# A change to a kernel

A Trainium2 kernel in raw Bass. Each change is traced through the code before it is run; then its result is given, and at the end why.

## The inputs

From the reference program:

~~~python
kernel_name = 'mk_flamingo_gated_d2_seqx_r8_045f1e'
~~~

The reference program's inputs, by name, type and shape:

~~~text
x: float32 [4, 256, 256]
ctx_1024: float32 [4, 1601, 128]
g_xattn: float32 [2]
g_ffn: float32 [2]
L0_xattn_Wq: float32 [256, 256]
L0_xattn_bq: float32 [256]
L0_xattn_Wk: float32 [128, 256]
L0_xattn_bk: float32 [256]
L0_xattn_Wv: float32 [128, 256]
L0_xattn_bv: float32 [256]
L0_xattn_Wkv_dca: float32 [128, 512]
L0_xattn_bkv_dca: float32 [512]
L0_xattn_qn_w: float32 [16]
L0_xattn_qn_b: float32 [16]
L0_xattn_kn_w: float32 [16]
L0_xattn_kn_b: float32 [16]
L0_xattn_kn_dca_w: float32 [16]
L0_xattn_kn_dca_b: float32 [16]
L0_xattn_Wo: float32 [256, 256]
L0_xattn_bo: float32 [256]
L0_ffn_gate_w: float32 [256, 32]
L0_ffn_w_gate: float32 [32, 256, 96]
L0_ffn_w_up: float32 [32, 256, 96]
L0_ffn_w_down: float32 [32, 96, 256]
L1_xattn_Wq: float32 [256, 2048]
L1_xattn_Wk: float32 [128, 2048]
L1_xattn_Wv: float32 [128, 2048]
L1_xattn_Wo: float32 [2048, 256]
L1_xattn_gq: float32 [128]
L1_xattn_gk: float32 [128]
L1_ffn_Wr: float32 [64, 256]
L1_ffn_router_bias: float32 [64]
L1_ffn_affinity: float32 [64, 4]
L1_ffn_te_W1: float32 [128, 256]
L1_ffn_te_b1: float32 [128]
L1_ffn_te_W2: float32 [4, 128]
L1_ffn_te_b2: float32 [4]
L1_ffn_Wg: float32 [64, 256, 64]
L1_ffn_Wu: float32 [64, 256, 64]
L1_ffn_Wd: float32 [64, 64, 256]
L1_ffn_Sg: float32 [2, 256, 256]
L1_ffn_Su: float32 [2, 256, 256]
L1_ffn_Sd: float32 [2, 256, 256]
~~~

## The kernel

This version passes the check below. Parts that the changes do not touch are left out, as marked.

~~~python
from contextlib import ExitStack
import numpy as np
import concourse.bass as bass
from concourse import mybir
F32 = mybir.dt.float32
F32R = mybir.dt.float32r
BF16 = mybir.dt.bfloat16
ALU = mybir.AluOpType
ACT = mybir.ActivationFunctionType
AX = mybir.AxisListType.X
P = 128
B, SQ, D = 4, 256, 256
KV, C = 1601, 128
NT = B * SQ // P
KD = D // P
TB = SQ // P
KT = -(-KV // P)
HALF = 512
# ... lines 19 to 23 left out
COL0 = [P * t for t in range(KT)] + [KMAIN]
HG = 4
# ... lines 26 to 31 stand in the diff
BANK1 = [t % 3 for t in range(KT - 1)] + [3]
KSQ = 7
E1, F1, TOP1, ND = 64, 64, 4, 4
NSH = 2
# ... lines 36 to 41 left out
def primed(count):
    return count + PRIME
class Steps:
    def __init__(self, eng, sem):
        self.eng, self.sem, self.n, self.i, self.per = eng, sem, 0, None, 0
    def did(self, ins):
        ins.then_inc(self.sem, 1)
        self.n += 1
    def wait(self):
        self.eng.wait_ge(self.sem, self.n if self.i is None else self.i * self.per + self.n)
    def do(self, ins):
        self.did(ins)
        self.wait()
    def enter(self, i, per):
        self.i, self.per, self.first = i, per, self.n
    def leave(self, rounds):
        assert self.n - self.first == self.per, (self.n - self.first, self.per)
        self.n = self.first + self.per * rounds
        self.i = None
def at(base, i, per, k):
    return base + k if i is None else i * per + (base + k)
PER0 = 43
def program(nc, a, out, stages=4):
    ctx = ExitStack()
    with ctx:
        def sem(name):
            return ctx.enter_context(nc.semaphore(name))
        def sb(name, shape, dt=F32, scope=ctx):
            return scope.enter_context(nc.sbuf_tensor("s_" + name, shape, dt))
        ps = ctx.enter_context(nc.psum_tensor("ps", [P, 8, 512], F32))
# ... lines 72 to 75 left out
        ones = sb("ones", [P, 8])
# ... lines 77 to 110 left out
        rq0 = sb("rq0", [P, 3, NT * H0], scope=sa)
        on0 = sb("on0", [P, 4 * HG, D0], scope=sa)
# ... lines 113 to 128 stand in the diff
        aff1 = sb("aff1", [ND, E1], scope=sc)
        te1 = sb("te1", [P, KD, P], scope=sc)
        teb1 = sb("teb1", [P, 1], scope=sc)
        te2 = sb("te2", [P, ND], scope=sc)
        teb2 = sb("teb2", [B, ND], scope=sc)
        xm = sb("xm", [P, KD * B], scope=sc)
        h1t = sb("h1t", [P, B], scope=sc)
        td = sb("td", [B, 4, ND], scope=sc)
        tdT = sb("tdT", [ND, B, P], scope=sc)
        rl = sb("rl", [P, NT, E1 + TOPS - TOP1], scope=sc)
        rr = sb("rr", [P, NT, E1 + TOPS - TOP1], scope=sc)
        re = sb("re", [P, NT, E1], scope=sc)
        rw = sb("rw", [P, NT, E1], scope=sc)
        m8 = sb("m8", [P, NT, TOPS], scope=sc)
# ... lines 143 to 150 stand in the diff
        wds = sb("wds", [P, 2, 2, D], F32R, scope=sc)
        xT = sb("xT", [P, 2, KD, NT * P], F32R, scope=sc)
        sg = sb("sg", [P, HALF], scope=sc)
        hh = sb("hh", [P, HALF], scope=sc)
        hw = sb("hw", [P, 2, HALF], scope=sc)
        hs = sb("hs", [P, 2, 2, HALF], F32R, scope=sc)
        sc.close()
# ... lines 158 to 175 left out
        wkv1 = sb("wkv1", [P, H1 * (C + D)], scope=sw)
        sw.close()
# ... lines 178 to 183 stand in the diff
            "x_loaded gates_loaded w0_loaded small0_loaded ctxT0_loaded "
            "router_loaded w1_loaded ctx1_loaded0 ctx1_loaded1 stored "
            "consts_made ident_made dve_steps act_steps pool_steps tanh_made "
            "ln_var ln_std ln_done ln_turned xnT_act xnT_dve "
            "q0_made q0_read q0_var q0_std qst_ready bound_sq bound_root bound0_ready "
            "qn_ready w0_centered q0_squared q0_scale misc_made misc_read k_squared k_sq_read k_var k_std k_normed "
            "hi_ready kst_ready vc_ready vg_ready scores0 probs0 pv0 o0_read "
# ... lines 191 to 197 stand in the diff
            "scores1 probs1 pv1 summed o1_read den_made den_read y1_made y1_added").split()}
        s = type("Sems", (), S)
        xf = a["x"].rearrange("b s d -> (b s) d").rearrange("(t p) d -> p t d", p=P)
        of = out.rearrange("b s d -> (b s) d").rearrange("(t p) d -> p t d", p=P)
        def act_turn(act, k):
            act.wait_ge(s.ln_var, k + 1)
            nc.scalar.activation(lnr[:], lnv[:], ACT.Sqrt).then_inc(s.ln_std, 1)
            for j in range(2):
                act.wait_ge(s.ln_turned, 16 * k + 8 * j + 4)
                nc.scalar.copy(xnT[:, 0, j * HALF:(j + 1) * HALF], ps[:, 2 * j, :]).then_inc(s.xnT_act, 1)
        def act_split(act, k):
# ... lines 209 to 223 stand in the diff
            return qq1[:, part, :].rearrange("p (h t n) -> p h t n", t=TB, n=P)[:, 4 * j:4 * j + 4, t, :]
        def rk_col(t, hp, j, r):
            return rk1[0:r, t, bass.ds(hp * 2 + j, 1)]
# ... lines 227 to 235 left out
        def pe_zero(pe):
            for j in range(4):
# ... lines 238 to 244 stand in the diff
                pe.wait_ge(s.w_split, loaded)
            for g in range(2):
# ... lines 247 to 271 stand in the diff
        MISC = [0, KT0 + 9, KT0 + 18, KT0 + 27]
        MISCB = KT0 + 36
        def misc(b, st, k, last=False):
            return b * MISCB + (MISC0 + MISC[st] + k - (KT0 if last and st else 0))
        def parts(ap):
            return ap.unsqueeze(2).to_broadcast([P, ap.shape[1], 2, D0])
# ... lines 278 to 280 left out
        def store(sp):
            halves = 2 if stages == 4 else 1
            n = NT // halves
            for half in range(halves):
                sp.wait_ge(s.x_updated, stages + half)
                sp.dma_start(of[:, half * n:(half + 1) * n, :], x[:, half * n:(half + 1) * n, :]).then_inc(s.stored, 16)
            sp.wait_ge(s.stored, 16 * halves)
        @block.sync
        def _(sp):
            for name in PRIMED:
                sp.sem_inc(S[name], PRIME)
            sp.dma_start(x[:], xf).then_inc(s.x_loaded, 16)
            for dst, src in ((wkv0[:], a["Wkv0"]), (wdca0[:], a["Wdca0"]), (bkv0[:], a["bkv0"]),
                             (wq0[:], a["L0_xattn_Wq"].rearrange("(k p) n -> p k n", p=P)), (bq0[:], a["bq0"])):
                sp.dma_start(dst, src).then_inc(s.w0_loaded, 16)
            sp.dma_start(ctxT0[:], a["ctxT"][0]).then_inc(s.ctxT0_loaded, 16)
            for dst, src in ((knwb[:], a["knwb"]), (qnw[:], a["qnw"]), (bnd[:], a["bnd"]), (bo0[:], a["bo0"]),
                             (wo0[:], a["L0_xattn_Wo"].rearrange("(k p) n -> p k n", p=P))):
                sp.dma_start(dst, src).then_inc(s.small0_loaded, 16)
            sp.dma_start(tg[:], a["gates"]).then_inc(s.gates_loaded, 16)
# ... lines 301 to 316 stand in the diff
                                 (rb1[:], a["rb1"]), (aff1[:], a["affT"]),
                                 (te1[:], a["te_W1T"].rearrange("(k p) n -> p k n", p=P)),
                                 (teb1[:], a["teb1"]), (te2[:], a["te_W2T"]), (teb2[:], a["teb2"])):
                    sp.dma_start(dst, src).then_inc(s.router_loaded, 16)
            if stages < 2:
# ... lines 322 to 338 stand in the diff
                if b == 0:
                    sp.wait_ge(s.wk_lo, 1)
                else:
                    sp.wait_ge(s.q1_turned, 4 * TB * b)
                sp.dma_start(stage[:, 0:KV], a["ctxT"][b]).then_inc(s.ctx1_loaded0, 16)
                st = stage[:, KV:].rearrange("p (t c) -> p t c", c=C)
                sp.dma_start(st[:, 0:KT - 1, :],
                             a["ctx_1024"][b, 0:P * (KT - 1), :].rearrange("(t p) c -> p t c", p=P)).then_inc(s.ctx1_loaded1, 16)
                sp.dma_start(st[0:ROWS1[-1], KT - 1, :], a["ctx_1024"][b, P * (KT - 1):KV, :]).then_inc(s.ctx1_loaded1, 16)
            if stages < 4:
                return store(sp)
            sp.wait_ge(s.x_updated, 3)
# ... lines 351 to 358 stand in the diff
                    n = slice(j * F1, (j + 1) * F1)
# ... lines 360 to 370 stand in the diff
            me = Steps(pool, s.pool_steps)
            g_ = nc.gpsimd
            me.do(g_.memset(ident[:], 0.0))
            g_.affine_select(out=ident[:], in_=ident[:], compare_op=ALU.not_equal, fill=1.0, base=0,
                             pattern=[[-1, P]], channel_multiplier=1).then_inc(s.ident_made, 1)
            me.did(g_.memset(ones[:], 1.0))
            me.do(g_.memset(vg[:], 1.0))
            for j in range(2):
                for t in (KT0 - 2, KT0 - 1):
                    me.did(g_.affine_select(out=vg[:, j, t], in_=vg[:, j, t], compare_op=ALU.is_gt, fill=0.0, base=ROWS0[t],
                                            pattern=[[0, HG], [0, 2 * D0]], channel_multiplier=-1))
# ... lines 382 to 385 left out
            def keys_hi(g, normed, kst_free):
# ... lines 387 to 393 left out
                g_.tensor_tensor(flat, flat, knwb[:, 1, :], ALU.add).then_inc(s.hi_ready, 1)
            def values_group(g, slot, pv, copied):
# ... lines 396 to 398 left out
                g_.tensor_tensor(vg[:, slot, :, :, 0:D0], vc[:, g], unit(vc[:, g]), ALU.mult).then_inc(s.vg_ready, 1)
            def take_values(g, read):
                pool.wait_ge(s.misc_read, primed(read))
                g_.tensor_tensor(vc[:, g], vx[:, g], unit(vx[:, g]), ALU.mult).then_inc(s.vc_ready, 1)
# ... lines 403 to 411 left out
            g_.tensor_tensor(q3, q3, qnw[:, 1, :].unsqueeze(1).to_broadcast([P, NT - TB, D]), ALU.add).then_inc(s.qn_ready, 1)
# ... lines 413 to 423 left out
            with pool.Fori(0, B - 1) as b:
# ... lines 425 to 427 left out
                me.leave(B - 1)
# ... lines 429 to 478 stand in the diff
            pool.wait_ge(s.wk_hi, 1)
            g_.tensor_tensor(wk1[:, 1, :], stage[:, 0:H1 * D1], wk1[:, 0, :].bitcast(F32), ALU.subtract).then_inc(s.wk_lo, 1)
            me.do(g_.memset(rk1[:], 1.0))
            g_.memset(acc1[:], 0.0).then_inc(s.sums_zeroed, 1)
            for tt in range(NT):
                pool.wait_ge(s.q1_scale, tt + 1)
# ... lines 485 to 499 stand in the diff
            act.wait_ge(s.gates_loaded, 16)
# ... lines 501 to 542 left out
            for j in range(4):
                nc.scalar.copy(xnT[:, j // 2, (j % 2) * HALF:(j % 2 + 1) * HALF], ps[:, j, :]).then_inc(s.cxT_act, 1)
            if stages < 2:
                return
            act_turn(act, 1)
# ... lines 548 to 555 stand in the diff
            act.wait_ge(s.w1_loaded, 16 * 7)
            nc.scalar.copy(wk1[:, 0, :], stage[:, 0:H1 * D1]).then_inc(s.wk_hi, 1)
            for b in range(B):
                act.wait_ge(s.ctx1_loaded0, 16 * (b + 1))
                act.wait_ge(s.scores1, primed(KT * 8 * b))
                nc.scalar.copy(ctxT1[:, 0, 0:KV], stage[:, 0:KV]).then_inc(s.ctxT_hi, 1)
# ... lines 562 to 564 left out
                nc.scalar.copy(ctx1[:, 0:KT - 1, :], st[:, 0:KT - 1, :]).then_inc(s.ctx_kept, 1)
                nc.scalar.copy(ctx1[0:ROWS1[-1], KT - 1, :], st[0:ROWS1[-1], KT - 1, :]).then_inc(s.ctx_kept, 1)
                def take_queries(tt, j):
# ... lines 568 to 572 left out
                    nc.scalar.copy(q1[:, 4 * j:4 * j + 4, :].rearrange("p h d -> p (h d)"), ps[:, 4 + j, :]).then_inc(s.q1_read, 1)
# ... lines 574 to 577 left out
                for q, u, n in key_tiles(b):
# ... lines 579 to 587 left out
                    if q % 2 == 1 and 4 <= u < 8:
                        j = u - 4
                        act.wait_ge(s.qq_made, 4 * tt + j + 1)
                        nc.scalar.copy(qq_out(0, j, q // 2), ps[:, 4 + j, :].rearrange("p (h n) -> p h n", h=4)).then_inc(s.qq_hi, 1)
# ... lines 592 to 597 left out
                nc.scalar.activation(rq1[0:1, 1, 0:1], ones[0:1, 0:1], ACT.Exp).then_inc(s.act_steps, 1)
                with act.Fori(0, H1 // 2) as hp:
                    k = KT * 8 * b
                    for t in range(KT):
                        act.wait_ge(s.scores1, primed(at(k, hp, KT, t + 1)))
                        act.wait_ge(s.pv1, primed(at(k, hp, KT, t - 2 if t >= 3 else t - 3)))
                        act.wait_ge(s.summed, primed(at(k, hp, KT, t - 2 if t >= 3 else t - 3)))
# ... lines 605 to 615 left out
            act.wait_ge(s.tl_shifted, 1)
# ... lines 617 to 626 stand in the diff
            pe.wait_ge(s.w0_centered, 1)
            def bank_free(m):
                pe.wait_ge(s.misc_read, primed(m - 1))
            def project(t, m, par, loaded):
                if t == 0:
                    pe.wait_ge(s.ctxT0_loaded, loaded)
# ... lines 633 to 745 left out
            pe.wait_ge(s.consts_made, 3)
            for t in range(NT):
                nc.tensor.matmul(ps[:, 7, t * E0:(t + 1) * E0], tri[:], selb[:, t, :], start=True, stop=False)
                ins = nc.tensor.matmul(ps[:, 7, t * E0:(t + 1) * E0], onesb[:], pre[:, t, :], start=False, stop=True)
            ins.then_inc(s.pos_made, 1)
            pe.wait_ge(s.w_ready, 1)
            for t in range(NT):
# ... lines 753 to 778 stand in the diff
            pe.wait_ge(s.w1_loaded, 16 * 7)
# ... lines 780 to 792 left out
            for b in range(B):
# ... lines 794 to 809 left out
                for q, u, n in key_tiles(b):
# ... lines 811 to 828 left out
                    product(ps[0:ROWS1[u], n % 4, :], ctx_cols(u),
                            lambda part: wk1[:, part, q * 512:(q + 1) * 512]).then_inc(s.k1_made, 1)
# ... lines 831 to 834 left out
                def scores1(hp, t):
                    if t < KT - 1:
                        pe.wait_ge(s.probs1, primed(hp * KT + (k0 + (t - 2 if t >= 3 else t - 3))))
                    product(ps[0:ROWS1[t], BANK1[t], :], ctx_cols(t),
                            lambda part: qq1[:, part, bass.ds(hp * (2 * SQ), 2 * SQ)]).then_inc(s.scores1, 1)
# ... lines 840 to 882 left out
            for t in range(NT):
                for k in range(KD):
                    nc.tensor.matmul(ps[:, 7, t * E1:(t + 1) * E1], xnT[:, k, t * P:(t + 1) * P], wr1[:, k, :],
                                     start=k == 0, stop=False)
                ins = nc.tensor.matmul(ps[:, 7, t * E1:(t + 1) * E1], tdT[:, t // TB, :], aff1[:], start=False, stop=True)
            ins.then_inc(s.logits_made, 1)
            pe.wait_ge(s.w_ready, 2)
            for t in range(NT):
# ... lines 891 to 926 stand in the diff
            me = Steps(dve, s.dve_steps)
            def statistics(tiles):
                for t in tiles:
                    me.did(v.bn_stats(bn[:, t, :], x[:, t, :]))
                me.wait()
                for t in tiles:
                    me.did(v.bn_aggr(mv[:, t, :], bn[:, t, :]))
            def norm(k):
# ... lines 935 to 938 left out
                for t in range(NT):
                    v.tensor_scalar(xn[:, t, :], x[:, t, :], mv[:, t, 0:1], lnv[:, t:t + 1],
                                    ALU.subtract, ALU.mult).then_inc(s.ln_done, 1)
                for j in range(2):
                    dve.wait_ge(s.ln_turned, 16 * k + 8 * (j + 1))
                    v.tensor_copy(xnT[:, 1, j * HALF:(j + 1) * HALF], ps[:, 2 * j + 1, :]).then_inc(s.xnT_dve, 1)
# ... lines 945 to 1001 left out
            def normed_keys(g, free):
                if free is not None:
                    dve.wait_ge(s.hi_ready, free)
                v.tensor_tensor(kgroup(kc, g), kgroup(kx, g), bc(s1[:, g * KT0 * HG:(g + 1) * KT0 * HG], D0),
                                ALU.mult).then_inc(s.k_normed, 1)
            def stack_queries(tile, g):
# ... lines 1008 to 1011 left out
                v.tensor_tensor(qst[:, 1, :, 1::2, :].bitcast(F32R), parts(qhead(tile, 1, g)), qst[:, 1, :, 0::2, :],
                                ALU.subtract).then_inc(s.qst_ready, 1)
            def qhead(tile, t, g):
                return qn[:, bass.ds(tile + t, 1), g * HG:(g + 1) * HG, :].rearrange("p t h d -> p (t h) d")
            def read_queries(slot, m, par, free):
                if free is not None:
                    dve.wait_ge(s.scores0, primed(free))
                dve.wait_ge(s.misc_made, m + 1)
                src = ps[:, 6 + par, :].rearrange("p (a n) -> p a n", a=2)
                me.did(v.tensor_copy(qg[0:64, slot, :, 0, :], src[0:64]))
                v.tensor_copy(qg[64:P, slot, :, 1, :], src[64:P]).then_inc(s.misc_read, 1)
            def keys_lo(g, ready):
                dve.wait_ge(s.hi_ready, ready)
                v.tensor_tensor(kst[:, :, 2:4, :].bitcast(F32R), parts(kgroup(kc, g)),
                                kst[:, :, 0:2, :], ALU.subtract).then_inc(s.kst_ready, 1)
# ... lines 1027 to 1041 left out
            def take_queries(j):
                dve.wait_ge(s.q0_made, j + 1)
                v.tensor_tensor(qn[:, 2 * j:2 * j + 2, :, :].rearrange("p t h d -> p t (h d)"),
                                ps[:, 4 + j, :].rearrange("p (t n) -> p t n", t=2),
                                bq0[:].unsqueeze(1).to_broadcast([P, 2, D]), ALU.add).then_inc(s.q0_read, 1)
# ... lines 1047 to 1119 left out
            def update(src, gate, half, last):
                xs = x[:, half * 4:half * 4 + 4, :].rearrange("p t n -> p (t n)")
                ins = v.scalar_tensor_tensor(out=xs, in0=src, scalar=tg[:, gate:gate + 1], in1=xs, op0=ALU.mult, op1=ALU.add)
                if last:
                    ins.then_inc(s.x_updated, 1)
                    dve.wait_ge(s.x_updated, last)
# ... lines 1126 to 1128 left out
            for half in range(2):
                update(ks[:, half * 4 * D:(half + 1) * 4 * D], 0, half, half)
            if stages < 2:
                return
            def shifted(E, k):
                dve.wait_ge(s.logits_made, k)
                lg = ps[:, 7, 0:NT * E].rearrange("p (t e) -> p t e", t=NT)
                me.do(v.tensor_copy(rr[:, :, 0:E], lg))
# ... lines 1137 to 1162 stand in the diff
            for t in range(NT):
                me.did(v.max(m8[:, t, :], re[:, t, 0:E0]))
            me.wait()
            for t in range(NT):
                me.did(v.match_replace(rr[:, t, 0:E0], m8[:, t, :], re[:, t, 0:E0], -1.0))
# ... lines 1168 to 1176 left out
            me.do(v.tensor_tensor(rw[:, :, 0:E0], rw[:, :, 0:E0], bc(rsm[:, 2, :], E0), ALU.mult))
            dve.wait_ge(s.pos_made, 1)
# ... lines 1179 to 1189 stand in the diff
            norm(2)
            dve.wait_ge(s.w1_loaded, 16 * 7)
# ... lines 1192 to 1200 left out
            for b in range(B):
# ... lines 1202 to 1208 left out
                v.tensor_tensor(ctxT1[:, 1, 0:KV], stage[:, 0:KV], ctxT1[:, 0, 0:KV].bitcast(F32), ALU.subtract).then_inc(s.ctxT_lo, 1)
                for q, u, n in key_tiles(b):
# ... lines 1211 to 1227 left out
                    if q % 2 == 1 and 5 <= u < 9:
                        j = u - 5
                        dve.wait_ge(s.qq_hi, 4 * tt + j + 1)
                        v.tensor_tensor(qq_out(1, j, q // 2), ps[:, 4 + j, :].rearrange("p (h n) -> p h n", h=4),
                                        qq_out(0, j, q // 2).bitcast(F32), ALU.subtract).then_inc(s.qq_read, 1)
# ... lines 1233 to 1236 left out
                with dve.Fori(0, H1 // 2) as hp:
                    me.enter(hp, 3)
                    k0 = KT * 8 * b
                    for t in range(KT):
                        r = ROWS1[t]
                        pt = p1[:, BANK1[t], :, :].rearrange("p a n -> p (a n)")
                        dve.wait_ge(s.probs1, primed(at(k0, hp, KT, t + 1)))
                        if t == 0:
                            dve.wait_ge(s.den_made, primed(at(8 * b, hp, 1, 0)))
                            v.tensor_copy(dsum[:], pt).then_inc(s.summed, 1)
                        else:
                            dve.wait_ge(s.summed, primed(at(k0, hp, KT, t)))
                            v.tensor_tensor(dsum[0:r, :], dsum[0:r, :], pt[0:r, :], ALU.add).then_inc(s.summed, 1)
                    dve.wait_ge(s.pv1, primed(at(k0, hp, KT, KT)))
                    v.tensor_copy(oT1[:], ps[:, 4, :]).then_inc(s.o1_read, 1)
                    dve.wait_ge(s.den_made, primed(at(8 * b, hp, 1, 1)))
                    v.reciprocal(rd1[:], ps[:, 7, 0:4]).then_inc(s.den_read, 1)
                    dve.wait_ge(s.den_read, primed(at(8 * b, hp, 1, 1)))
                    dve.wait_ge(s.y1_made, at(8 * b, hp, 1, 1))
# ... lines 1256 to 1266 left out
                    dve.wait_ge(s.y1_added, primed(at(8 * b, hp, 1, 1)))
# ... lines 1268 to 1280 left out
            v.tensor_scalar(td[:, 0, :], td[:, 1, :], td[:, 2, 0:1], None, ALU.subtract).then_inc(s.tl_shifted, 1)
# ... lines 1282 to 1295 left out
            for t in range(NT):
                me.did(v.match_replace(rr[:, t, :], m8[:, t, :], rl[:, t, :], FAR))
            me.wait()
            me.do(v.tensor_scalar(rr[:, :, 0:E1], rr[:, :, 0:E1], 0.5 * FAR, None, ALU.is_gt))
            me.do(v.tensor_tensor(rw[:], re[:], rr[:, :, 0:E1], ALU.mult))
            me.do(v.tensor_reduce(rsm[:, 1, :], rw[:], AX, ALU.add))
            me.do(v.scalar_tensor_tensor(out=rsm[:, 2, :], in0=rsm[:, 3, :], scalar=1e-8, in1=rsm[:, 1, :],
# ... lines 1303 to 1316 stand in the diff
def _layout(i):
    import numpy as np
    def rows(v, n=128):
        return np.ascontiguousarray(np.broadcast_to(v, (n,) + v.shape))
# ... lines 1321 to 1365 left out
~~~

## The check

Each version is built for the chip and then run in the instruction-level simulator with its race detector on. The run must end, and the outputs must be finite and agree with the reference within bounds. A version can fail by a data race, a semaphore race, a deadlock, NaN or inf, wrong values, a read of memory that it has not written, or a refusal by the build. The simulator fills memory that was never written with NaN and refuses most reads of bytes that still belong to an earlier tile. The race detector takes semaphore waits and drains, with what follows from them, as order. Queue order serves between TensorE's matmuls and transposes, except in the row-tile case below; on another engine it does not order a compute instruction's write after an earlier compute instruction's read, whatever the distance. It also counts as data races, when nothing orders them, two engines on one PSUM bank and 32-partition quadrant, reads included; two matmuls from different row tiles of one tiling mode into one bank and quadrant; and two Pool instructions in which different Q7 cores both read or both write the same 16 partitions, the cores being counted from each operand's start partition. A wait on an engine's compute instruction covers its earlier compute instructions. Most reads of SBUF or PSUM bytes last written under another tensor's name are refused, padding included.

## Change 1, to the kernel above

~~~diff
--- before.py
+++ after.py
@@ -26,6 +26,8 @@
 NG = H0 // HG
 SCALE0 = D0 ** -0.5
 E0, I0, TOP0 = 32, 96, 8
+U0 = E0 * I0 // P
+PIECES0 = (((0, 0, 96, 0), (1, 0, 32, 96)), ((1, 32, 64, 0), (2, 0, 64, 64)), ((2, 64, 32, 0), (3, 0, 96, 32)))
 CAP = 2 * (B * SQ * TOP0 // E0)
 H1, D1 = 16, 128
 ROWS1 = [P] * (KT - 1) + [KV - P * (KT - 1)]
@@ -113,16 +115,12 @@
         sa.close()
         tri = sb("tri", [P, P], BF16)
         onesb = sb("onesb", [P, P], BF16)
-        sel1 = sb("sel1", [P, E1, F1], BF16)
-        wT1a = sb("wT1a", [P, NT * P], BF16)
-        wT1b = sb("wT1b", [P, NT * P], BF16)
         g1 = sb("g1", [P, 4])
         g1r = sb("g1r", [P, 3, D1])
         zb = sb("zb", [P, HALF], BF16)
-        ones512 = sb("ones512", [1, NT * P], BF16)
         sc = ExitStack()
-        sel0 = sb("sel0", [3 * E0, E0, I0], BF16, scope=sc)
-        wT0 = sb("wT0", [3 * E0, NT * P], BF16, scope=sc)
+        wtf = sb("wtf", [E1, NT * P], scope=sc)
+        wB = sb("wB", [P, 2, NT * P], scope=sc)
         gatew = sb("gatew", [P, KD, E0], scope=sc)
         wr1 = sb("wr1", [P, KD, E1], scope=sc)
         rb1 = sb("rb1", [P, E1], scope=sc)
@@ -143,8 +141,6 @@
         rsm = sb("rsm", [P, 6, NT], scope=sc)
         selb = sb("selb", [P, NT, E0], BF16, scope=sc)
         pre = sb("pre", [P, NT, E0], BF16, scope=sc)
-        mid0 = sb("mid0", [E1, NT * P], BF16, scope=sc)
-        rem1 = sb("rem1", [E1, NT * P], scope=sc)
         wgu = sb("wgu", [P, 2, 2, KD, P], scope=sc)
         wd = sb("wd", [P, 2, D], scope=sc)
         wgus = sb("wgus", [P, 2, 2, 2, KD, P], F32R, scope=sc)
@@ -178,6 +174,8 @@
         qq1 = sb("qq1", [P, 2, H1 * SQ], F32R, scope=se)
         se.close()
         acc1 = xn
+        w0s = nc.dram_tensor("w0s", (E0, NT * P), F32, kind="Internal").ap()
+        w1s = nc.dram_tensor("w1s", (E1, NT * P), F32, kind="Internal").ap()
         wvT1 = wkv1[:, 0:H1 * C].rearrange("p (h c) -> p h c", h=H1)
         wo1 = wkv1[:, H1 * C:].rearrange("p (h n) -> p h n", h=H1)
         S = {n: sem(n) for n in (
@@ -191,7 +189,7 @@
             "ctx_made cx_turned cxT_act y0_made x_updated "
             "logits_made r_shifted r_exp sel_ready pos_made w_ready w_turned wT_ready "
             "xm_ready te_made te_gelu tl_made tl_shifted tl_exp td_ready td_turned tdT_ready "
-            "g_made u_made w_made silu_made h1_made h_made hs_hi hs_lo down_done wslot0 wslot1 w_split xT_hi xT_lo "
+            "g_made u_made silu_made h1_made h_made hs_hi hs_lo down_done wslot0 wslot1 bslot0 bslot1 wT_stored w_split xT_hi xT_lo "
             "m1_made m1_read bound1_ready "
             "k1_made k1_squared k1_reduced k1_var k1_std rk1_ready sums_zeroed q1_scale wk_hi wk_lo ctxT_hi ctxT_lo ctx_kept "
             "q1_made q1_read q1_var q1_std q1_normed q1_turned q1T_ready qq_made qq_hi qq_read "
@@ -209,15 +207,19 @@
             for j in range(KD):
                 act.wait_ge(s.xnT_dve if j else s.xnT_act, 2 * (k + 1))
                 nc.scalar.copy(xT[:, 0, j, :], xnT[:, j, :]).then_inc(s.xT_hi, 1)
-        def act_ffn(act, u0, i, units, rows):
+        def act_ffn(act, u0, i, units, q0):
             for j in range(units):
-                u = at(u0, i, 4, j)
                 act.wait_ge(s.g_made, at(u0, i, 4, j + 1))
-                act.wait_ge(s.h1_made, primed(u))
-                nc.scalar.activation(sg[0:rows, :], ps[0:rows, 4, :], ACT.Silu).then_inc(s.silu_made, 1)
+                if q0 is None:
+                    act.wait_ge(s.h_made, primed(at(u0, i, 4, j)))
+                else:
+                    act.wait_ge(s.h1_made, primed(at(q0, i, 4, j)))
+                    if i is None or j == 0:
+                        act.wait_ge(s.h_made, primed(u0))
+                nc.scalar.activation(sg[:], ps[:, 4, :], ACT.Silu).then_inc(s.silu_made, 1)
                 act.wait_ge(s.h_made, primed(at(u0, i, 4, j + 1)))
-                act.wait_ge(s.down_done, primed(at(u0 + (2 if u0 >= 2 * E0 else 1), i, 4, j - 1)))
-                nc.scalar.copy(hs[0:rows, j % 2, 0, :], hw[0:rows, j % 2, :]).then_inc(s.hs_hi, 1)
+                act.wait_ge(s.down_done, primed(at(u0 + (2 if u0 >= 2 * U0 else 1), i, 4, j - 1)))
+                nc.scalar.copy(hs[:, j % 2, 0, :], hw[:, j % 2, :]).then_inc(s.hs_hi, 1)
         def key_tiles(b):
             return [(q, u, (4 * b + q) * KT + u) for q in range(4) for u in range(KT)]
         def qq_out(part, j, t):
@@ -238,7 +240,7 @@
                 ins = nc.tensor.matmul(ps[:, j, :], zb[:, 0:P], zb[:], start=True, stop=False, skip_group_check=True)
             ins.then_inc(s.down_done, 1)
         PRODUCT = ((0, 0), (0, 1), (1, 0))
-        def pe_up(pe, u0, i, j, rows, weight, loaded):
+        def pe_up(pe, u0, i, j, loaded):
             slot, half = j // 2 % 2, j % 2
             n = slice(half * HALF, (half + 1) * HALF)
             if half == 0:
@@ -247,25 +249,20 @@
                 if g == 0:
                     pe.wait_ge(s.silu_made, at(u0, i, 4, j))
                 else:
-                    pe.wait_ge(s.h1_made, primed(at(u0, i, 4, j)))
+                    pe.wait_ge(s.h_made, primed(at(u0, i, 4, j)))
                 ops = [(k, w, x_) for k in range(KD) for w, x_ in PRODUCT]
                 for c, (k, w, x_) in enumerate(ops):
-                    ins = nc.tensor.matmul(ps[0:rows, 4 + g, :], wgus[:, slot, w, g, k, 0:rows], xT[:, x_, k, n],
+                    ins = nc.tensor.matmul(ps[:, 4 + g, :], wgus[:, slot, w, g, k, :], xT[:, x_, k, n],
                                            start=c == 0, stop=c == len(ops) - 1)
                 ins.then_inc(s.u_made if g else s.g_made, 1)
-            pe.wait_ge(s.h_made, primed(at(u0, i, 4, j)))
-            parts = weight(i, j)
-            for k, (sel, wt) in enumerate(parts):
-                ins = nc.tensor.matmul(ps[0:rows, 6, :], sel, wt[:, n], start=k == 0, stop=k == len(parts) - 1)
-            ins.then_inc(s.w_made, 1)
-        def pe_down(pe, u0, i, j, rows):
+        def pe_down(pe, u0, i, j):
             slot, half = j // 2 % 2, j % 2
             pe.wait_ge(s.hs_lo, primed(at(u0, i, 4, j + 1)))
             for t in range(4):
                 tt = half * 4 + t
                 for h, w in PRODUCT:
                     ins = nc.tensor.matmul(ps[:, tt // 2, (tt % 2) * D:(tt % 2 + 1) * D],
-                                           hs[0:rows, j % 2, h, t * P:(t + 1) * P], wds[0:rows, slot, w, :],
+                                           hs[:, j % 2, h, t * P:(t + 1) * P], wds[:, slot, w, :],
                                            start=False, stop=False, skip_group_check=True)
             ins.then_inc(s.down_done, 1)
         MISC0 = KT0 + 1 + 7
@@ -301,16 +298,26 @@
             for b in range(1, B):
                 sp.wait_ge(s.misc_made, KT0 if b == 1 else misc(b - 2, 0, 1 + KT0))
                 sp.dma_start(ctxT0[:], a["ctxT"][b]).then_inc(s.ctxT0_loaded, 16)
-            def weights(slot, split, g_src, u_src, d_src, rows):
+            def unit0(i, m, split):
+                slot, w = m % 2, s.wslot1 if m % 2 else s.wslot0
                 if split is not None:
                     sp.wait_ge(s.w_split, split)
-                w = s.wslot1 if slot else s.wslot0
-                cols = slice(0, rows)
-                for j, src in enumerate((g_src, u_src)):
-                    sp.dma_start(wgu[:, slot, j, :, cols], src.rearrange("(k p) n -> p k n", p=P)).then_inc(w, 16)
-                sp.dma_start(wd[cols, slot, :], d_src).then_inc(w, 16)
-            def expert0(e, slot, split):
-                weights(slot, split, a["L0_ffn_w_gate"][e], a["L0_ffn_w_up"][e], a["L0_ffn_w_down"][e], I0)
+                for de, c, n, r in PIECES0[m % 3]:
+                    e = i * 8 + (m // 3 * 4 + de)
+                    for j, name in enumerate(("L0_ffn_w_gate", "L0_ffn_w_up")):
+                        sp.dma_start(wgu[:, slot, j, :, r:r + n], a[name][e][:, c:c + n].rearrange("(k p) n -> p k n", p=P)).then_inc(w, 16)
+                    sp.dma_start(wd[r:r + n, slot, :], a["L0_ffn_w_down"][e][c:c + n, :]).then_inc(w, 16)
+            def shares0(i, m, free):
+                slot, w = m % 2, s.bslot1 if m % 2 else s.bslot0
+                if free is not None:
+                    sp.wait_ge(s.h1_made, primed(free))
+                for de, c, n, r in PIECES0[m % 3]:
+                    e = i * 8 + (m // 3 * 4 + de)
+                    sp.dma_start(wB[r:r + n, slot, :], w0s[bass.ds(e, 1), :].to_broadcast([n, NT * P])).then_inc(w, 16)
+            def store_shares(dst, E, k):
+                sp.wait_ge(s.wT_ready, k)
+                sp.dma_start(dst, wtf[0:E, :]).then_inc(s.wT_stored, 16)
+                sp.wait_ge(s.wT_stored, 16 * k)
             def load_router():
                 for dst, src in ((gatew[:], a["L0_ffn_gate_w"].rearrange("(k p) n -> p k n", p=P)),
                                  (wr1[:], a["WrT"].rearrange("(k p) n -> p k n", p=P)),
@@ -322,17 +329,25 @@
                 return store(sp)
             sp.wait_ge(s.x_updated, 1)
             load_router()
-            expert0(0, 0, None)
-            expert0(1, 1, None)
+            unit0(0, 0, None)
+            unit0(0, 1, None)
             for dst, src in ((stage[:, 0:H1 * D1], a["L1_xattn_Wk"]), (wvT1, a["WvT1"]),
                              (wo1, a["L1_xattn_Wo"].rearrange("(h d) n -> d h n", d=D1)),
                              (wkT1[:], a["WkT1"]),
                              (wq1[:], a["L1_xattn_Wq"].rearrange("(k p) n -> p k n", p=P)),
                              (g1[:, 0:2], a["g1"]), (g1r[:, 0:2, :], a["g1r"])):
                 sp.dma_start(dst, src).then_inc(s.w1_loaded, 16)
-            with sp.Fori(1, E0 // 2) as i:
-                for slot in range(2):
-                    expert0(i * 2 + slot, slot, i * 2 + (slot - 1))
+            store_shares(w0s, E0, 1)
+            shares0(0, 0, None)
+            shares0(0, 1, None)
+            with sp.Fori(0, U0 // 6 - 1) as i:
+                for m in range(2, 8):
+                    unit0(i, m, i * 6 + (m - 1))
+                    shares0(i, m, i * 12 + (2 * m - 2))
+            for m in range(2, 6):
+                i = U0 // 6 - 1
+                unit0(i, m, i * 6 + m - 1)
+                shares0(i, m, i * 12 + 2 * m - 2)
             if stages < 3:
                 return store(sp)
             for b in range(B):
@@ -351,8 +366,13 @@
             load_router()
             def shared(j, slot, split):
                 i, cols = j // 2, slice(j % 2 * P, (j % 2 + 1) * P)
-                weights(slot, split, a["L1_ffn_Sg"][i, :, cols], a["L1_ffn_Su"][i, :, cols], a["L1_ffn_Sd"][i, cols, :], P)
-            def pair1(e, slot, split):
+                if split is not None:
+                    sp.wait_ge(s.w_split, split)
+                w = s.wslot1 if slot else s.wslot0
+                for k, src in enumerate((a["L1_ffn_Sg"][i, :, cols], a["L1_ffn_Su"][i, :, cols])):
+                    sp.dma_start(wgu[:, slot, k, :, :], src.rearrange("(k p) n -> p k n", p=P)).then_inc(w, 16)
+                sp.dma_start(wd[:, slot, :], a["L1_ffn_Sd"][i, cols, :]).then_inc(w, 16)
+            def pair1(e, slot, split, free):
                 sp.wait_ge(s.w_split, split)
                 w = s.wslot1 if slot else s.wslot0
                 for j in range(2):
@@ -360,11 +380,18 @@
                     for k, name in enumerate(("L1_ffn_Wg", "L1_ffn_Wu")):
                         sp.dma_start(wgu[:, slot, k, :, n], a[name][e * 2 + j].rearrange("(k p) n -> p k n", p=P)).then_inc(w, 16)
                     sp.dma_start(wd[n, slot, :], a["L1_ffn_Wd"][e * 2 + j]).then_inc(w, 16)
+                w = s.bslot1 if slot else s.bslot0
+                sp.wait_ge(s.h1_made, primed(free))
+                for j in range(2):
+                    sp.dma_start(wB[j * F1:(j + 1) * F1, slot, :], w1s[bass.ds(e * 2 + j, 1), :].to_broadcast([F1, NT * P])).then_inc(w, 16)
             for j in range(2 * NSH):
-                shared(j, j % 2, None if j < 2 else E0 + j - 1)
-            with sp.Fori(0, E1 // 4) as i:
+                shared(j, j % 2, None if j < 2 else U0 + j - 1)
+            store_shares(w1s, E1, 2)
+            for r in range(2):
+                pair1(r, r, U0 + 2 * NSH + r - 1, 2 * U0)
+            with sp.Fori(1, E1 // 4) as i:
                 for slot in range(2):
-                    pair1(i * 2 + slot, slot, i * 2 + (E0 + 2 * NSH + slot - 1))
+                    pair1(i * 2 + slot, slot, i * 2 + (U0 + 2 * NSH + slot - 1), i * 4 + (2 * U0 + 2 * slot - 2))
             store(sp)
         @block.gpsimd
         def _(pool):
@@ -429,50 +456,36 @@
             for st in range(NG):
                 step(B - 1, st, True)
             pool.wait_ge(s.x_updated, 1)
-            me.did(g_.memset(tri[:], 1.0))
-            me.do(g_.memset(sel0[:], 0.0))
+            me.do(g_.memset(tri[:], 1.0))
             g_.affine_select(out=tri[:], in_=tri[:], compare_op=ALU.is_gt, fill=0.0, base=0,
                              pattern=[[1, P]], channel_multiplier=-1).then_inc(s.consts_made, 1)
             g_.memset(onesb[:], 1.0).then_inc(s.consts_made, 1)
             g_.memset(zb[:], 0.0).then_inc(s.consts_made, 1)
-            for j in range(3):
-                me.do(g_.affine_select(out=sel0[:], in_=sel0[:], compare_op=ALU.not_equal, fill=1.0, base=-j * E0,
-                                       pattern=[[-1, E0], [0, I0]], channel_multiplier=1))
-            g_.memset(ones512[:], 1.0).then_inc(s.consts_made, 1)
-            def tables1():
-                g_.memset(wT1b[:], 0.0).then_inc(s.consts_made, 1)
-                me.do(g_.memset(sel1[:], 0.0))
-                for j in range(2):
-                    me.do(g_.affine_select(out=sel1[:], in_=sel1[:], compare_op=ALU.not_equal, fill=1.0, base=-j * E1,
-                                           pattern=[[-1, E1], [0, F1]], channel_multiplier=1))
-                g_.memset(ones512[0:1, 0:1], 1.0).then_inc(s.consts_made, 1)
             def stream_rest(k):
                 pool.wait_ge(s.xT_hi, KD * k)
                 g_.tensor_tensor(xT[:, 1], xnT[:], xT[:, 0].bitcast(F32), ALU.subtract).then_inc(s.xT_lo, 1)
-            def split_weights(slot, loaded, free, rows):
+            def split_weights(slot, loaded, free):
                 pool.wait_ge(s.wslot1 if slot else s.wslot0, loaded)
                 if free is not None:
                     pool.wait_ge(s.down_done, primed(free))
-                cols = slice(0, rows)
-                gu = wgu[:, slot].rearrange("p g k n -> p (g k) n")[:, :, cols]
-                gus = [wgus[:, slot, part].rearrange("p g k n -> p (g k) n")[:, :, cols] for part in range(2)]
-                d, ds = wd[cols, slot, :], [wds[cols, slot, part, :] for part in range(2)]
+                gu = wgu[:, slot].rearrange("p g k n -> p (g k) n")
+                gus = [wgus[:, slot, part].rearrange("p g k n -> p (g k) n") for part in range(2)]
+                d, ds = wd[:, slot, :], [wds[:, slot, part, :] for part in range(2)]
                 me.did(g_.tensor_tensor(gus[0], gu, ones[:, 0:1].unsqueeze(2).to_broadcast(list(gu.shape)), ALU.mult))
-                me.do(g_.tensor_tensor(ds[0], d, ones[cols, 0:1].to_broadcast(list(d.shape)), ALU.mult))
+                me.do(g_.tensor_tensor(ds[0], d, ones[:, 0:1].to_broadcast(list(d.shape)), ALU.mult))
                 me.did(g_.tensor_tensor(gus[1], gu, gus[0].bitcast(F32), ALU.subtract))
                 g_.tensor_tensor(ds[1], d, ds[0].bitcast(F32), ALU.subtract).then_inc(s.w_split, 1)
             if stages < 2:
                 return
             for e in range(2):
-                split_weights(e, 48, None, I0)
+                split_weights(e, 96, None)
                 if e == 0:
                     stream_rest(1)
-            with pool.Fori(1, E0 // 2) as i:
+            with pool.Fori(1, U0 // 2) as i:
                 me.enter(i - 1, 6)
                 for slot in range(2):
-                    split_weights(slot, i * 48 + 48, i * 4 + (2 * slot - 1), I0)
-                me.leave(E0 // 2 - 1)
-            tables1()
+                    split_weights(slot, i * 96 + 96, i * 4 + (2 * slot - 1))
+                me.leave(U0 // 2 - 1)
             if stages < 3:
                 return
             pool.wait_ge(s.ln_turned, 48)
@@ -485,15 +498,15 @@
                 g_.tensor_tensor(q1, q1, rq1[:, 1, :].unsqueeze(2).to_broadcast([P, H1, D1]), ALU.mult).then_inc(s.q1_normed, 1)
             if stages < 4:
                 return
-            base, m0 = 48 * E0 // 2, 2 + 2 * E0
+            base, m0 = 96 * U0 // 2, 2 + 2 * U0
             for j in range(2 * NSH):
-                split_weights(j % 2, base + 48 * (j // 2 + 1), None if j < 2 else m0 + 2 * (j - 1), P)
+                split_weights(j % 2, base + 48 * (j // 2 + 1), None if j < 2 else m0 + 2 * (j - 1))
                 if j == 0:
                     stream_rest(2)
             with pool.Fori(0, E1 // 4) as i:
                 me.enter(i, 6)
                 for slot in range(2):
-                    split_weights(slot, i * 96 + (base + 96 + 96), i * 4 + (m0 + 2 * (2 * NSH + slot - 1)), P)
+                    split_weights(slot, i * 96 + (base + 96 + 96), i * 4 + (m0 + 2 * (2 * NSH + slot - 1)))
                 me.leave(E1 // 4)
         @block.scalar
         def _(act):
@@ -548,8 +561,8 @@
             act_split(act, 1)
             act.wait_ge(s.r_shifted, 1)
             nc.scalar.activation(re[:, :, 0:E0], rl[:, :, 0:E0], ACT.Exp).then_inc(s.r_exp, 1)
-            with act.Fori(0, E0 // 2) as i:
-                act_ffn(act, 0, i, 4, I0)
+            with act.Fori(0, U0 // 2) as i:
+                act_ffn(act, 0, i, 4, 0)
             if stages < 3:
                 return
             act_turn(act, 2)
@@ -617,10 +630,10 @@
             nc.scalar.activation(td[:, 1, :], td[:, 0, :], ACT.Exp).then_inc(s.tl_exp, 1)
             act.wait_ge(s.r_shifted, 2)
             nc.scalar.activation(re[:], rl[:, :, 0:E1], ACT.Exp).then_inc(s.r_exp, 1)
-            u0 = 2 * E0
-            act_ffn(act, u0, None, 8, P)
+            u0 = 2 * U0
+            act_ffn(act, u0, None, 8, None)
             with act.Fori(0, E1 // 4) as i:
-                act_ffn(act, u0 + 8, i, 4, P)
+                act_ffn(act, u0 + 8, i, 4, u0)
         @block.tensor
         def _(pe):
             pe.wait_ge(s.ident_made, 1)
@@ -753,26 +766,22 @@
                 ins = nc.tensor.transpose(ps[0:E0, 4 + t // 4, (t % 4) * P:(t % 4 + 1) * P], rw[:, t, 0:E0], ident[:])
             ins.then_inc(s.w_turned, 1)
             pe.wait_ge(s.wT_ready, 1)
-            pe.wait_ge(s.consts_made, 4)
             pe_zero(pe)
-            def weight0(i, j):
-                e = i * 2 + j // 2
-                return [(sel0[:, bass.ds(e, 1), :].rearrange("p e n -> p (e n)"), wT0)]
             pe.wait_ge(s.xT_lo, 1)
-            pe_up(pe, 0, 0, 0, I0, weight0, 1)
-            last = E0 // 2 - 1
+            pe_up(pe, 0, 0, 0, 1)
+            last = U0 // 2 - 1
             with pe.Fori(0, last) as i:
                 for j in range(4):
                     if j < 3:
-                        pe_up(pe, 0, i, j + 1, I0, weight0, i * 2 + ((j + 1) // 2 + 1))
+                        pe_up(pe, 0, i, j + 1, i * 2 + ((j + 1) // 2 + 1))
                     else:
                         i1 = i + 1
-                        pe_up(pe, 0, i1, 0, I0, weight0, i1 * 2 + 1)
-                    pe_down(pe, 0, i, j, I0)
+                        pe_up(pe, 0, i1, 0, i1 * 2 + 1)
+                    pe_down(pe, 0, i, j)
             for j in range(4):
                 if j < 3:
-                    pe_up(pe, 4 * last, None, j + 1, I0, lambda _, jj: weight0(last, jj), 2 * last + (j + 1) // 2 + 1)
-                pe_down(pe, 4 * last, None, j, I0)
+                    pe_up(pe, 4 * last, None, j + 1, 2 * last + (j + 1) // 2 + 1)
+                pe_down(pe, 4 * last, None, j)
             if stages < 3:
                 return
             pe_turn(pe, 2)
@@ -891,36 +900,29 @@
                 ins = nc.tensor.transpose(ps[0:E1, 4 + t // 4, (t % 4) * P:(t % 4 + 1) * P], rw[:, t, :], ident[:])
             ins.then_inc(s.w_turned, 1)
             pe.wait_ge(s.wT_ready, 2)
-            pe.wait_ge(s.consts_made, 6)
             pe_zero(pe)
-            u0 = 2 * E0
-            def weight_one(i, j):
-                return [(onesb[0:1, :], ones512)]
-            def weight1(i, j):
-                e = i * 4 + j // 2 * 2
-                sel = sel1[:].rearrange("p e n -> p (e n)")[:, bass.ds(e * F1, 2 * F1)]
-                return [(sel, wT1a), (sel, wT1b)]
+            u0, first = 2 * U0, U0 + 2 * NSH
             pe.wait_ge(s.xT_lo, 2)
-            pe_up(pe, u0, None, 0, P, weight_one, E0 + 1)
+            pe_up(pe, u0, None, 0, U0 + 1)
             for j in range(8):
                 if j < 7:
-                    pe_up(pe, u0, None, j + 1, P, weight_one, E0 + (j + 1) // 2 + 1)
+                    pe_up(pe, u0, None, j + 1, U0 + (j + 1) // 2 + 1)
                 else:
-                    pe_up(pe, u0 + 8, None, 0, P, lambda i, jj: weight1(0, jj), E0 + 2 * NSH + 1)
-                pe_down(pe, u0, None, j, P)
+                    pe_up(pe, u0 + 8, None, 0, first + 1)
+                pe_down(pe, u0, None, j)
             last = E1 // 4 - 1
             with pe.Fori(0, last) as i:
                 for j in range(4):
                     if j < 3:
-                        pe_up(pe, u0 + 8, i, j + 1, P, weight1, i * 2 + (E0 + 2 * NSH + (j + 1) // 2 + 1))
+                        pe_up(pe, u0 + 8, i, j + 1, i * 2 + (first + (j + 1) // 2 + 1))
                     else:
                         i1 = i + 1
-                        pe_up(pe, u0 + 8, i1, 0, P, weight1, i1 * 2 + (E0 + 2 * NSH + 1))
-                    pe_down(pe, u0 + 8, i, j, P)
+                        pe_up(pe, u0 + 8, i1, 0, i1 * 2 + (first + 1))
+                    pe_down(pe, u0 + 8, i, j)
             for j in range(4):
                 if j < 3:
-                    pe_up(pe, u0 + 8 + 4 * last, None, j + 1, P, lambda _, jj: weight1(last, jj), 2 * last + (E0 + 2 * NSH + (j + 1) // 2 + 1))
-                pe_down(pe, u0 + 8 + 4 * last, None, j, P)
+                    pe_up(pe, u0 + 8 + 4 * last, None, j + 1, 2 * last + (first + (j + 1) // 2 + 1))
+                pe_down(pe, u0 + 8 + 4 * last, None, j)
         @block.vector
         def _(dve):
             v = nc.vector
@@ -1137,26 +1139,26 @@
                 me.do(v.tensor_reduce(rsm[:, 0, :], rr[:, :, 0:E], AX, ALU.max))
                 v.tensor_tensor(rl[:, :, 0:E], rr[:, :, 0:E], bc(rsm[:, 0, :], E), ALU.subtract).then_inc(s.r_shifted, 1)
                 dve.wait_ge(s.r_exp, k)
-            def weights_parts(E, dsts, k):
+            def keep_shares(E, k):
                 dve.wait_ge(s.w_turned, k)
-                wt = ps[0:E, 4:6, :].rearrange("p a n -> p (a n)")
-                me.do(v.tensor_copy(dsts[0], wt))
-                me.do(v.tensor_tensor(rem1[0:E, :], wt, dsts[0], ALU.subtract))
-                me.did(v.tensor_copy(dsts[1], rem1[0:E, :]))
-                me.do(v.tensor_copy(mid0[0:E, :], rem1[0:E, :]))
-                v.tensor_tensor(dsts[2], rem1[0:E, :], mid0[0:E, :], ALU.subtract).then_inc(s.wT_ready, 1)
-            def ffn(u0, i, units, rows):
+                v.tensor_copy(wtf[0:E, :], ps[0:E, 4:6, :].rearrange("p a n -> p (a n)")).then_inc(s.wT_ready, 1)
+            def ffn(u0, i, units, q0):
                 for j in range(units):
-                    dve.wait_ge(s.silu_made, at(u0, i, 4, j + 1))
+                    n = slice((j % 2) * HALF, (j % 2 + 1) * HALF)
+                    if q0 is not None:
+                        dve.wait_ge(s.silu_made, at(u0, i, 4, j + 1))
+                        if j % 2 == 0:
+                            dve.wait_ge(s.bslot1 if j // 2 else s.bslot0, at(16 * q0, i, 32, 0) + 32)
+                        dve.wait_ge(s.h_made, primed(at(u0, i, 4, j)))
+                        v.tensor_tensor(hh[:], sg[:], wB[:, j // 2, n], ALU.mult).then_inc(s.h1_made, 1)
+                        dve.wait_ge(s.h1_made, primed(at(q0, i, 4, j + 1)))
+                    else:
+                        dve.wait_ge(s.silu_made, at(u0, i, 4, j + 1))
                     dve.wait_ge(s.u_made, at(u0, i, 4, j + 1))
-                    dve.wait_ge(s.h_made, primed(at(u0, i, 4, j)))
-                    v.tensor_tensor(hh[0:rows, :], sg[0:rows, :], ps[0:rows, 5, :], ALU.mult).then_inc(s.h1_made, 1)
-                    dve.wait_ge(s.h1_made, primed(at(u0, i, 4, j + 1)))
-                    dve.wait_ge(s.w_made, at(u0, i, 4, j + 1))
-                    dve.wait_ge(s.down_done, primed(at(u0 + (2 if u0 >= 2 * E0 else 1), i, 4, j - 1)))
-                    v.tensor_tensor(hw[0:rows, j % 2, :], hh[0:rows, :], ps[0:rows, 6, :], ALU.mult).then_inc(s.h_made, 1)
+                    dve.wait_ge(s.down_done, primed(at(u0 + (2 if u0 >= 2 * U0 else 1), i, 4, j - 1)))
+                    v.tensor_tensor(hw[:, j % 2, :], sg[:] if q0 is None else hh[:], ps[:, 5, :], ALU.mult).then_inc(s.h_made, 1)
                     dve.wait_ge(s.hs_hi, primed(at(u0, i, 4, j + 1)))
-                    v.tensor_tensor(hs[0:rows, j % 2, 1, :], hw[0:rows, j % 2, :], hs[0:rows, j % 2, 0, :].bitcast(F32),
+                    v.tensor_tensor(hs[:, j % 2, 1, :], hw[:, j % 2, :], hs[:, j % 2, 0, :].bitcast(F32),
                                     ALU.subtract).then_inc(s.hs_lo, 1)
             norm(1)
             shifted(E0, 1)
@@ -1179,11 +1181,11 @@
             wf = rw[:, :, 0:E0]
             v.scalar_tensor_tensor(out=wf, in0=ps[:, 7, 0:NT * E0].rearrange("p (t e) -> p t e", t=NT), scalar=float(CAP),
                                    in1=wf, op0=ALU.is_lt, op1=ALU.mult).then_inc(s.w_ready, 1)
-            weights_parts(E0, [wT0[0:E0, :], wT0[E0:2 * E0, :], wT0[2 * E0:3 * E0, :]], 1)
-            with dve.Fori(0, E0 // 2) as i:
-                ffn(0, i, 4, I0)
+            keep_shares(E0, 1)
+            with dve.Fori(0, U0 // 2) as i:
+                ffn(0, i, 4, 0)
             for half in range(2):
-                dve.wait_ge(s.down_done, primed(2 * E0 + half))
+                dve.wait_ge(s.down_done, primed(2 * U0 + half))
                 update(ps[:, 2 * half:2 * half + 2, :].rearrange("p a n -> p (a n)"), 2, half, 2 * half)
             if stages < 3:
                 return
@@ -1303,14 +1305,13 @@
                                          op0=ALU.mult, op1=ALU.add))
             me.do(v.reciprocal(rsm[:, 4, :], rsm[:, 2, :]))
             v.tensor_tensor(rw[:], rw[:], bc(rsm[:, 4, :], E1), ALU.mult).then_inc(s.w_ready, 1)
-            dve.wait_ge(s.consts_made, 6)
-            weights_parts(E1, [wT1a[0:E1, :], wT1a[E1:2 * E1, :], wT1b[0:E1, :]], 2)
-            u0 = 2 * E0
-            ffn(u0, None, 8, P)
+            keep_shares(E1, 2)
+            u0 = 2 * U0
+            ffn(u0, None, 8, None)
             with dve.Fori(0, E1 // 4) as i:
-                ffn(u0 + 8, i, 4, P)
+                ffn(u0 + 8, i, 4, u0)
             for half in range(2):
-                dve.wait_ge(s.down_done, primed(2 + 2 * E0 + 8 + E1 - 1 + half))
+                dve.wait_ge(s.down_done, primed(2 + 2 * U0 + 8 + E1 - 1 + half))
                 xs = x[:, half * 4:half * 4 + 4, :].rearrange("p t n -> p (t n)")
                 v.scalar_tensor_tensor(out=xs, in0=ps[:, 2 * half:2 * half + 2, :].rearrange("p a n -> p (a n)"), scalar=tg[:, 3:4],
                                        in1=xs, op0=ALU.mult, op1=ALU.add).then_inc(s.x_updated, 1)
~~~

### Trace

1. Hunks in diff order.
- Constants: U0 = 32·96/128 = 24 units; PIECES0 gives two expert pieces per unit.
- SBUF: sel0, sel1, wT0, wT1a, wT1b, ones512, mid0, rem1 removed; wtf [64,1024] and wB [128,2,1024] added in scope sc.
- DRAM: w0s and w1s added.
- Semaphores: w_made removed; bslot0, bslot1, wT_stored added.
- act_ffn, pe_up, pe_down: full 128 rows, new waits, bank 6 product dropped.
- SP: unit0, shares0, store_shares, pair1 with a `free` argument.
- Pool: tables removed, split counts 96 per slot.
- ACT, PE, DVE: loops over U0, new keep_shares and ffn.

2. Do the pieces cover the experts? m%3=0: expert 0 columns 0..95 at rows 0..95, expert 1 columns 0..31 at rows 96..127. m%3=1: expert 1 columns 32..95, expert 2 columns 0..63. m%3=2: expert 2 columns 64..95, expert 3 all 96. Every unit fills 128 rows. SP issues m=0,1, then i=0,1,2 with m=2..7 (units 2..19), then i=3 with m=2..5 (units 20..23). At i=2, m=7 (unit 19), e = 16+8+1 = 25 and 26; unit 19 = 3·6+1, so experts 24+1 and 24+2. These match.

3. wslot counts in layer 0: six DMAs per unit give 96. Pool waits 96, then `i * 96 + 96`; at i=11 it waits 1152 = 12·96. unit0 for unit g waits w_split ≥ g-1, so unit g-2 has been split before its slot is refilled. The layer 1 base is `96 * U0 // 2` = 1152, which agrees.

4. Shares in layer 0. `v.tensor_copy(wtf[0:E, :], ...)` increments wT_ready. SP waits for it, stores to w0s, and waits `wT_stored, 16 * k` before any wB load, so the DRAM read follows a landed write; the Trainium skill's DMA page asks for exactly that completion wait. wB is fully written: pieces 96+32, 64+64, 32+96. shares0 for unit g waits h1_made ≥ 2g-2, which is both halves of unit g-2, so the slot's readers are done. Closed.

5. DVE wait on the shares in layer 0: `at(16 * q0, i, 32, 0) + 32` with q0=0 gives 32(i+1). shares0 adds two DMAs of 16 = 32 per unit, and one unit per slot falls in each trip. First trip 32, middle trip i=5 gives 192, last trip i=11 gives 384. Each slot receives 12·32 = 384. Agrees.

6. Order around sg, hh, hw and hs. ACT's write of sg for half k waits h1_made primed(k), so product k-1 has read sg. DVE's write of hh waits h_made primed(k), so hh's previous reader is done. hw's write waits down_done at k; one increment comes from pe_zero, so downs 0..k-2 are complete, and each had waited hs_lo, which covers DVE's own read of that hw slot. ACT's read of hw was awaited through hs_hi two halves earlier. hs is guarded by the same down_done wait. No race.

7. PSUM: bank 4 is written after silu_made k; bank 5 after h_made primed(k), which follows DVE's read of it. Bank 6 is unused here. The turned shares sit in banks 4 and 5, and PE waits wT_ready 1 before pe_up. Closed.

8. Removed consts_made increments: Pool now gives three (tri, onesb, zb). The former waits for 4 and 6 are deleted on PE and DVE, leaving `consts_made, 3`. No printed wait is stranded.

9. Engine legality: the wB product has two full-partition SBUF inputs starting in the same quadrant; the second product takes one PSUM input. Pool touches SBUF only. The new tables need 12 KiB per partition while over 20 KiB are removed, so space does not grow.

10. Layer 1 shared units: ffn(48, None, 8, None) uses no wB and no h1_made. DVE does sg times bank 5; ACT waits h_made primed(48+j). Weights: shared gives 3·16 = 48 per unit, and Pool waits 1152+48 and 1152+96. Shared j=2 waits w_split 25, j=3 waits 26. The eight halves finish with h_made at 56.

11. Layer 1 routed units. `ffn(u0 + 8, i, 4, u0)` has q0 = 48. h1_made targets: 48+4i+j+1; h1_made ends layer 0 at 48 and the shared units add none, so the count agrees. SP's first pairs wait h1_made primed(48), already met.

12. Is the bslot target right in layer 1? The line `dve.wait_ge(s.bslot1 if j // 2 else s.bslot0, at(16 * q0, i, 32, 0) + 32)` gives 16·48 + 32i + 32 = 768 + 32(i+1); at i=0 this is 800. bslot0 holds 384 from layer 0 (step 5). q0 counts halves over both slots: 48 halves are 24 units, 12 per slot, at 32 each = 384, which is 8·q0. The target uses twice that.

13. Can bslot0 still reach 800? pair1 adds two DMAs of 16 = 32 each. pair1(0,0) brings bslot0 to 416 and pair1(1,1) brings bslot1 to 416. The next, i=1 slot 0, waits h1_made primed(4+96-2 = 98)? Evaluating the argument: `i * 4 + (2 * U0 + 2 * slot - 2)` = 4+48+0-2 = 50. h1_made is 48 and its 49th increment stands behind DVE's wait for 800. SP therefore stops. Even with every pair issued, a slot would reach only 384 + 16·32 = 896, short of the last target 1280.

14. Could priming lift bslot0? The wait has no `primed(...)`. PRIMED's contents are in left-out lines that the diff does not touch, while bslot0 and bslot1 are names it introduces; layer 0's waits of 32(i+1) are also unprimed. No other printed line increments them. The cycle holds: DVE waits bslot0, SP waits h1_made, ACT waits h1_made for its second half, and PE runs out of silu_made and hs_lo.

15. Anything earlier? wtf's second write by DVE follows layer 0's store: SP saw wT_stored before issuing the share loads, and DVE waited on those. The w1s read follows `wT_stored` at 32. Pair weights for units 28 and 29 wait w_split 27 and 28, consistent with slot reuse. No earlier fault appears.

16. Weighing: layer 0 counts close, and the accesses traced there are ordered. The layer 1 bslot base of 768 against an actual 384 is certain on every schedule and stops DVE at the first routed half. The forecast is a hang in the second feed-forward layer, with no race found before it.

Verdict before the run: it deadlocks (chance of passing: 3 in 100).

### Result

The version deadlocked.

~~~text
DeadlockException: Deadlock detected!
simulate(): machine quiescent with 42 timeline(s) still parked — deadlock:
  core 0 I-10603: parked on SemWait { wait: SyncWait { sync_type: semaphore, id: 181, ant_name: Some("bslot0"), wait_mode: sem_ge_reg, wait_value: None, wait_reg: Some("DVE_tmp_10599") }, receive_overhead_ns: 11 }
  core 0 I-10713: parked on SemWait { wait: SyncWait { sync_type: semaphore, id: 174, ant_name: Some("h1_made"), wait_mode: sem_ge_reg, wait_value: None, wait_reg: Some("SP_tmp_473") }, receive_overhead_ns: 0 }
  core 0 I-3487: parked on SemWait { wait: SyncWait { sync_type: semaphore, id: 175, ant_name: Some("h_made"), wait_mode: sem_ge_reg, wait_value: None, wait_reg: Some("Activation_tmp_3484") }, receive_overhead_ns: 4 }
  core 0 I-8194: parked on SemWait { wait: SyncWait { sync_type: semaphore, id: 175, ant_name: Some("h_made"), wait_mode: sem_ge_reg, wait_value: None, wait_reg: Some("PE_tmp_8191") }, receive_overhead_ns: 29 }
[cut]
~~~

## Trying a fix

Steps 12 and 13 found it: `I-10603`, with `DVE_tmp_10599`, is DVE's wait on `bslot0` for 800 where 416 arrives, and `I-10713` is SP's on `h1_made`. Activation and PE park on `h_made`; the rest is cut. The base must be `8 * q0`, 384, which leaves layer 0 unchanged.

~~~diff
--- before.py
+++ after.py
@@ -1149,5 +1149,5 @@
                         dve.wait_ge(s.silu_made, at(u0, i, 4, j + 1))
                         if j % 2 == 0:
-                            dve.wait_ge(s.bslot1 if j // 2 else s.bslot0, at(16 * q0, i, 32, 0) + 32)
+                            dve.wait_ge(s.bslot1 if j // 2 else s.bslot0, at(8 * q0, i, 32, 0) + 32)
                         dve.wait_ge(s.h_made, primed(at(u0, i, 4, j)))
                         v.tensor_tensor(hh[:], sg[:], wB[:, j // 2, n], ALU.mult).then_inc(s.h1_made, 1)
~~~

The first routed target becomes 384 + 32 = 416, which the first pair of each slot supplies, and the last becomes 384 + 15 * 32 + 32 = 896, the full supply. Each refill follows the product that read the slot, so no later increment can satisfy a wait early. The routed half of layer 1 now runs for the first time; its `wslot`, `w_split`, `h1_made` and `down_done` counts close on paper, with `down_done` ending at 122. A hidden ordering or value fault there is the remaining risk, and a small one. Chance of passing: 93 in 100.

The patched version passed the check.

The run confirms that the base 384 ends the deadlock and that layer 1's routed half then gives right values without a race; the patched version was not run on a chip. The patch cures the fault: each wait still covers the load of `wB` that its product reads, and layer 0's targets are unchanged. Nothing of the change is given up, and the wait occurs at no other place.

## Why change 1 failed

The rule, from the code, is that a `wait_ge` must be reachable from increments that do not themselves depend on that wait. Here the base has to be counted for one slot's semaphore, while `q0` counts halves over both slots. Before the change the shares came through bank 6 under `w_made`, one increment for each half, so its base was `u0` itself. A chip would hang too (not run): the Trainium skill on hangs lists unsatisfiable semaphore waits.

The trace in hindsight. The forecast was right, and its cause is the real one. Steps 12 and 13 decided it.

Step 13's "primed(4+96-2 = 98)" is wrong; the same step corrects it to 50. Step 14's "ACT waits h1_made for its second half" is false: ACT is still in its first routed half, at `h_made` 57. Also false there is "PE runs out of silu_made and hs_lo": `silu_made` has reached 57, and PE stops on `h_made` 57 inside `pe_up`, before that `pe_down`.

Step 14 had to argue around PRIMED's left-out contents; the deadlock on `bslot0` settles that no priming filled the gap. The patched version keeps everything else, so no other fault in the traced lines fails this check.

To carry over. When one wait formula serves two phases over alternating slots, compute its base per slot (units per slot times increment per unit) at the first trip of the later phase; a phase that starts at zero hides a wrong factor.
